# A change to a kernel

A Trainium2 kernel in Tile. Each change is traced through the code before it is run; then its result is given, and at the end why.

## The inputs

The reference program's inputs, by name, type and shape:

~~~text
L0_attn_x: float32 [16, 512, 128]
L0_attn_k1: float32 [16, 128]
L0_attn_k2: float32 [16, 128]
L0_attn_k3: float32 [16, 128]
L0_attn_a1: float32 [16, 64, 1]
L0_attn_a2: float32 [16, 64, 1]
L0_attn_b1: float32 [16, 64, 1]
L0_attn_b2: float32 [16, 64, 1]
L0_attn_c: float32 [16, 64, 1]
L0_attn_value_weight: float32 [16, 128, 64]
L0_attn_output_weight: float32 [16, 128, 64]
L0_ffn_Wr: float32 [128, 8]
L0_ffn_br: float32 [8]
L0_ffn_W1: float32 [8, 128, 256]
L0_ffn_b1: float32 [8, 256]
L0_ffn_W2: float32 [8, 256, 128]
L0_ffn_b2: float32 [8, 128]
L1_attn_Wqkv: float32 [384, 128]
L1_attn_Wout: float32 [128, 128]
L1_attn_Wpos: float32 [16, 4]
L1_attn_coeffs: float32 [4, 101]
L1_ffn_gate_w: float32 [8, 128]
L1_ffn_shared_gate: float32 [256, 128]
L1_ffn_shared_up: float32 [256, 128]
L1_ffn_shared_down: float32 [128, 256]
L1_ffn_r_gate: float32 [8, 256, 128]
L1_ffn_r_up: float32 [8, 256, 128]
L1_ffn_r_down: float32 [8, 128, 256]
~~~

## The kernel

This version passes the check below. Lines that stand in the diff are not repeated here, as marked.

~~~python
from contextlib import ExitStack
import numpy as np
import concourse.bass as bass
import concourse.tile as tile
from concourse import mybir
from concourse._compat import with_exitstack
# ... lines 7 to 12 stand in the diff
P = 128
B, N, W = 16, 512, 128
NT = N // P
H0, A0, P0 = 16, 64, 64
HA = H0 * A0
E0, F0 = 8, 256
H1, D1 = 16, 8
NG = 4
NFILT, NTAPS, RES = 4, 101, 64
# ... lines 22 to 27 stand in the diff
TWOPI_HI = 6.28125
TWOPI_LO = 0.0019353071795864769
PI_BELOW = 3.1415925
ROUND = 1.5 * 2.0**23
@with_exitstack
def block_kernel(ctx: ExitStack, tc: tile.TileContext, d, out: bass.AP):
    nc = tc.nc
    cp = ctx.enter_context(tc.tile_pool(name="const", bufs=1))
    dp = ctx.enter_context(tc.tile_pool(name="dram", bufs=1, space=bass.MemoryType.DRAM))
    ps = ctx.enter_context(tc.tile_pool(name="ps", bufs=3, space=bass.MemoryType.PSUM))
    psa = ctx.enter_context(tc.tile_pool(name="psa", bufs=2, space=bass.MemoryType.PSUM))
    def pair(name):
        return ps.tile([P, 2, N], F32, tag="pair", name=name)
    def bank(name):
        return psa.tile([P, N], F32, tag="one", name=name)
    def load(name, shape, src=None, pool=cp):
        t = pool.tile(shape, F32, tag=name, name=name)
        nc.sync.dma_start(t, d[name] if src is None else src)
        return t
    ident = cp.tile([P, P], F32, tag="ident", name="ident")
    make_identity(nc, ident)
    ones = cp.tile([P, P], F32, tag="ones", name="ones")
    nc.gpsimd.memset(ones, 1.0)
    tri = cp.tile([P, P], F32, tag="tri", name="tri")
    nc.gpsimd.affine_select(
# ... lines 53 to 58 stand in the diff
    for i in range(2):
        v = cp.tile([P, NT, H1 * VW + 32 - VW], F32, tag=f"vaug{i}", name=f"vaug{i}")
        nc.gpsimd.memset(v, 0.0)
        for t in range(NT):
            nc.gpsimd.memset(
                v[:, t, : H1 * VW].rearrange("p (h c) -> p h c", c=VW)[:, :, D1:], 1.0
            )
        vaug.append(v)
        m = cp.tile([P, NT, P], F32, tag=f"mpad{i}", name=f"mpad{i}")
        nc.gpsimd.memset(m, 0.0)
        mpad.append(m)
    p1 = cp.tile([P, NT, H0], F32, tag="p1", name="p1")
    p2e = cp.tile([P, NT, H0], F32, tag="p2e", name="p2e")
    bias = cp.tile([P, H1, BIASW], F32, tag="bias", name="bias")
    bias16 = bias.bitcast(BF16)
    ident16 = cp.tile([P, P], BF16, tag="ident16", name="ident16")
    nc.vector.tensor_copy(ident16, ident)
    def clip(dst, src):
        nc.vector.tensor_scalar(dst, src, -20.0, 20.0, ALU.max, ALU.min)
    with tc.tile_pool(name="setup", bufs=1) as sp:
        ab = load("ab", [P, 4, 8], pool=sp)
        lin = load("lin", [P, N], d["lin"].partition_broadcast(P), pool=sp)
        cblk = load("cblk", [P, 8, H0], pool=sp)
        taps = load("taps", [NTAPS, NFILT], pool=sp)
        fir = load("fir", [NTAPS, RES], pool=sp)
        wpos = load("wpos", [NFILT, H1], pool=sp)
        dist = load("dist", [RES, 2 * N], pool=sp)
        k3 = load("k3", [P, 3 * H0])
        vw = load("vw", [P, HA])
        ow = load("ow", [P, HA // P, W])
# ... lines 89 to 107 stand in the diff
            for half in range(2):
                arg = sp.tile([P, 4, N], F32, tag="arg", name=f"arg{which}{half}", bufs=2)
                for c in range(4):
                    j = 4 * half + c
                    nc.vector.tensor_scalar(
                        arg[:, c, :], lin, ab[:, which, j : j + 1],
                        ab[:, 2 + which, j : j + 1], ALU.mult, ALU.add,
                    )
                turns = sp.tile([P, 4, N], F32, tag="turns", name=f"turns{which}{half}")
                nc.vector.tensor_scalar(turns, arg, INV2PI, ROUND, ALU.mult, ALU.add)
                nc.vector.tensor_scalar(turns, turns, ROUND, None, ALU.subtract)
                for part in (TWOPI_HI, TWOPI_LO):
                    nc.vector.scalar_tensor_tensor(
                        arg, turns, -part, arg, ALU.mult, ALU.add
                    )
                nc.vector.tensor_scalar(arg, arg, -PI_BELOW, PI_BELOW, ALU.max, ALU.min)
                sn = sp.tile([P, 4, N], F32, tag="sn", name=f"sn{which}{half}", bufs=2)
                nc.scalar.activation(sn, arg, AF.Sin)
                sines.append(sn)
            for t in range(NT):
                for j in range(8):
                    nc.tensor.matmul(
                        acc[:, t * H0 : (t + 1) * H0],
                        sines[j // 4][:, j % 4, t * P : (t + 1) * P],
                        cblk[:, j, :],
                        start=(j == 0), stop=(j == 7),
                    )
            av = acc[:, : NT * H0].rearrange("p (t h) -> p t h", h=H0)
            if which == 0:
                nc.vector.tensor_copy(p1, av)
            else:
                clip(p2e, av)
                nc.scalar.activation(p2e, p2e, AF.Exp)
        t1 = bank("fir_ps")
        nc.tensor.matmul(t1[:NFILT, :RES], taps, fir, start=True, stop=True)
        s1 = sp.tile([NFILT, RES], F32, tag="s1", name="s1")
        nc.vector.tensor_copy(s1, t1[:NFILT, :RES])
        t2 = bank("mix_ps")
        nc.tensor.matmul(t2[:RES, :H1], s1, wpos, start=True, stop=True)
        s2 = sp.tile([RES, H1], F32, tag="s2", name="s2")
        nc.vector.tensor_copy(s2, t2[:RES, :H1])
        s3 = sp.tile([H1, 2 * N], F32, tag="s3", name="s3")
        for half in range(2):
            t3 = bank(f"dist_ps{half}")
            nc.tensor.matmul(
                t3[:H1, :], s2, dist[:, half * N : (half + 1) * N], start=True, stop=True
            )
            nc.vector.tensor_copy(s3[:, half * N : (half + 1) * N], t3[:H1, :])
        line = dp.tile([H1, 2 * N], F32, tag="line", name="line")
        nc.sync.dma_start(line, s3)
        flip = sp.tile([P, P], F32, tag="flip", name="flip")
        nc.gpsimd.affine_select(
            out=flip, in_=ones, compare_op=ALU.is_equal, fill=0.0, base=1 - P,
            pattern=[[1, P]], channel_multiplier=1,
        )
        for h in range(H1):
            slid = sp.tile([P, BIASW], F32, tag="slid", name=f"slid{h}", bufs=3)
            nc.sync.dma_start(
                slid,
                bass.AP(line.tensor, line.offset + h * 2 * N, [[1, P], [1, BIASW]]),
            )
            for half in range(2):
                cut = slice(half * BIASW // 2, (half + 1) * BIASW // 2)
                t4 = bank(f"turn_ps{h}_{half}")
                nc.tensor.matmul(
                    t4[:, : BIASW // 2], flip, slid[:, cut], start=True, stop=True
                )
                nc.vector.tensor_copy(bias[:, h, cut], t4[:, : BIASW // 2])
    wp = ctx.enter_context(tc.tile_pool(name="work", bufs=2))
# ... lines 177 to 183 stand in the diff
    def tok(ap):
        return ap.rearrange("p (t w) -> p t w", w=W)
    def col(t):
        return slice(t * P, (t + 1) * P)
    def layernorm(x, name):
        st = small("st", f"st_{name}", NT, 6)
        mv = small("mv", f"mv_{name}", NT, 2)
        for t in range(NT):
            nc.vector.bn_stats(st[:, t, :], x[:, t, :])
            nc.vector.bn_aggr(mv[:, t, :], st[:, t, :])
        rs = small("rs", f"rs_{name}", NT)
        nc.gpsimd.tensor_scalar(rs, mv[:, :, 1], EPS, None, ALU.add)
        nc.gpsimd.tensor_tensor(rs, rs, mhalf, ALU.pow)
        for t in range(NT):
            nc.vector.tensor_scalar(
                x[:, t, :], x[:, t, :], mv[:, t, 0:1], rs[:, t : t + 1],
                ALU.subtract, ALU.mult,
            )
    def transposed(x, name):
# ... lines 203 to 229 stand in the diff
        for t in range(NT):
            nc.tensor.matmul(scv[:, t, :], xt[:, col(t)], k3, start=True, stop=True)
        ex = small("ex", f"ex_{b}", NT, 48)
        nc.vector.tensor_tensor(ex[:, :, :H0], scv[:, :, :H0], p1, ALU.add)
        nc.vector.tensor_copy(ex[:, :, H0:], scv[:, :, H0:])
        clip(ex, ex)
        nc.scalar.activation(ex, ex, AF.Exp)
        e, dg, xg = ex[:, :, :H0], ex[:, :, H0 : 2 * H0], ex[:, :, 2 * H0 :]
        ce = bank(f"ce_{b}")
        cev = ce[:, : NT * H0].rearrange("p (t h) -> p t h", h=H0)
        for t in range(NT):
            for s in range(t + 1):
                nc.tensor.matmul(
                    cev[:, t, :], tri if s == t else ones, e[:, s, :],
                    start=(s == 0), stop=(s == t),
                )
        gg = small("gg", f"gg_{b}", NT, H0)
        nc.vector.tensor_tensor(gg, p2e, xg, ALU.mult)
        den = small("den", f"den_{b}", NT, H0)
        nc.vector.tensor_tensor(den, cev, gg, ALU.mult)
        nc.vector.tensor_tensor(den, den, dg, ALU.add)
        nc.vector.reciprocal(den, den)
        nc.vector.tensor_tensor(gg, gg, den, ALU.mult)
        own = small("own", f"own_{b}", NT, H0)
        nc.vector.reciprocal(own, e)
        nc.vector.tensor_tensor(own, own, dg, ALU.mult)
        nc.vector.tensor_tensor(own, own, den, ALU.mult)
        y = bank(f"y0_{b}")
        carry = None
        def heads(s, t):
            return s[:, t, :].unsqueeze(2).to_broadcast([P, H0, A0])
        def split(s):
            return s.rearrange("p f (h a) -> p (f h) a", a=A0)
        def sums(t):
            nonlocal carry
            n = f"{b}_{t}"
            pv = pair(f"pv_{n}")
            for hf in range(2):
                nc.tensor.matmul(
                    pv[:, hf, :], xt[:, col(t)], vw[:, hf * N : (hf + 1) * N],
                    start=True, stop=True,
                )
            ev = wide2("w2", f"ev_{n}")
            nc.vector.tensor_tensor(split(ev), split(pv), heads(e, t), ALU.mult)
            cum = pair(f"cum_{n}")
            for hf in range(2):
                nc.tensor.matmul(cum[:, hf, :], tri, ev[:, hf, :], start=True, stop=(t == 0))
                if t:
                    nc.tensor.matmul(
                        cum[:, hf, :], ones, carry[:, hf, :], start=False, stop=True
                    )
            if t == 0:
                carry = ev
            elif t == 1:
                s = wide2("carry", f"carry_{n}", 1)
                nc.gpsimd.tensor_tensor(s, carry, ev, ALU.add)
                carry = s
            elif t == 2:
                nc.gpsimd.tensor_tensor(carry, carry, ev, ALU.add)
            self_ = wide2("w2", f"self_{n}")
            nc.gpsimd.tensor_tensor(split(self_), split(ev), heads(own, t), ALU.mult)
            return cum, self_
        def mixed(t, cum, self_):
            n = f"{b}_{t}"
            o = wide2("w2", f"o0_{n}")
            nc.vector.tensor_tensor(split(o), split(cum), heads(gg, t), ALU.mult)
            nc.vector.tensor_tensor(o, o, self_, ALU.add)
            po = pair(f"po_{n}")
            for hf in range(2):
                for c in range(4):
                    nc.tensor.transpose(po[:, hf, col(c)], o[:, hf, col(c)], ident)
            ot = wide2("w2", f"ot0_{n}")
            nc.scalar.copy(ot, po)
            for hf in range(2):
                for c in range(4):
                    nc.tensor.matmul(
                        y[:, col(t)], ot[:, hf, col(c)], ow[:, 4 * hf + c, :],
                        start=(hf == 0 and c == 0), stop=(hf == 1 and c == 3),
# ... lines 308 to 365 stand in the diff
        pv = bank(f"pv1_{b}")
        for t in range(NT):
            nc.tensor.matmul(pv[:, col(t)], xt[:, col(t)], wv, start=True, stop=True)
        nc.scalar.copy(
# ... lines 370 to 376 stand in the diff
            nc.tensor.matmul(pq[:, 0, :], wq[:, g, :], xt, start=True, stop=True)
            nc.tensor.matmul(pq[:, 1, :], wk[:, g, :], xt, start=True, stop=True)
            q = wide("q", f"q_{n}")
            nc.scalar.activation(q, pq[:, 0, :], AF.Copy, scale=D1 ** -0.5)
            k = wide("k", f"k_{n}")
            nc.scalar.activation(k, pq[:, 1, :], AF.Identity, bias=kone)
            qr = wp.tile([P, N], BF16, tag="qr", name=f"qr_{n}")
            nc.scalar.copy(qr, q)
            kr = wp.tile([P, N], BF16, tag="kr", name=f"kr_{n}")
            nc.scalar.copy(kr, k)
            return q, k, qr, kr
        def maxima(g, it, qr, kr):
            u = (NT - 1 - it) * P
            top = mpad[g % 2].rearrange("p t (j c) -> p t j c", c=32)[:, it, :, D1]
            for jp in range(2):
                s = pair(f"s_{b}_{g}_{it}_{jp}")
                for i in range(2):
                    nc.tensor.matmul(
                        s[:, i, :], ident16, bias16[:, 4 * g + 2 * jp + i, 2 * u + 1 : 2 * (u + N) : 2],
                        start=True, stop=False,
                    )
                for i in range(2):
                    r = slice(64 * jp + 32 * i, 64 * jp + 32 * i + 32)
                    nc.tensor.matmul(
                        s[:, i, :], qr[r, col(it)], kr[r, :], start=False, stop=True
                    )
                nc.vector.tensor_reduce(
                    top[:, 2 * jp : 2 * jp + 2], s, AX.X, ALU.max, negate=True
                )
        def shifted(g, q):
            pm = bank(f"pm_{b}_{g}")
            for it in range(NT):
                nc.tensor.transpose(pm[:, col(it)], mpad[g % 2][:, it, :], ident)
            nc.vector.tensor_tensor(q, q, pm, ALU.add)
        def weighted(g, jt, q, k, acc):
            u = (NT - 1 - jt) * P
            s = [pair(f"st_{b}_{g}_{jt}_{jp}") for jp in range(2)]
            for jp in (1, 0):
                for i in range(2):
                    r = slice(64 * jp + 32 * i, 64 * jp + 32 * i + 32)
                    nc.tensor.matmul(
                        s[jp][:, i, :], k[r, col(jt)], q[r, :], start=True, stop=True
                    )
            p = []
            for jp in range(2):
                h = 4 * g + 2 * jp
                p.append(wide2("w2", f"p_{b}_{g}_{jt}_{jp}"))
                nc.vector.tensor_tensor(p[jp], s[jp], bias[:, h : h + 2, u : u + N], ALU.add)
                nc.scalar.activation(p[jp], p[jp], AF.Exp)
            for j in range(4):
                h = 4 * g + j
                nc.tensor.matmul(
                    acc[32 * j : 32 * j + 32, :], va[:, jt, h * VW : h * VW + 32],
                    p[j // 2][:, j % 2, :],
                    start=(jt == 0), stop=(jt == NT - 1),
                )
        def normalised(g, acc):
# ... lines 434 to 440 stand in the diff
            rc = small("rc", f"rc_{n}", NT, 4)
            nc.vector.reciprocal(rc, puv[:, :, :, D1])
            nc.vector.tensor_tensor(
                o[:, :, 32 * g : 32 * g + 32].rearrange("p t (j c) -> p t j c", c=D1),
                puv[:, :, :, :D1],
                rc.unsqueeze(3).to_broadcast([P, NT, 4, D1]),
                ALU.mult,
            )
# ... lines 449 to 454 stand in the diff
            acc = bank(f"av_{b}_{g}")
            for t in range(NT):
# ... lines 457 to 462 stand in the diff
        ot = transposed(o, f"o1_{b}")
        y = bank(f"y1_{b}")
# ... lines 465 to 520 stand in the diff
    return t.reshape(W, NG, P)
def _layouts(v):
    pre0, pre1 = "L0_attn_", "L1_attn_"
    f0, f1 = "L0_ffn_", "L1_ffn_"
    x = v[pre0 + "x"]
    wqkv = v[pre1 + "Wqkv"]
    cblk = np.zeros((2, P0, 8, H0), np.float32)
    b2 = np.zeros((NT, 32, NT, W), np.float32)
    for t in range(NT):
        b2[t, :E0, t] = v[f0 + "b2"]
    for h in range(H0):
        cblk[h % 2, :, h // 2, h] = v[pre0 + "c"][h, :, 0]
    ramp = np.linspace(0.0, 1.0, RES, dtype=np.float32)
    fir = np.zeros((NTAPS, RES), np.float32)
    for t in range(RES):
        fir[t, t:] = ramp[: RES - t]
    away = np.abs(np.arange(2 * N) - (N - 1)).astype(np.float32) / np.float32(N - 1)
    at = np.clip(np.round(away * np.float32(RES - 1)).astype(np.int32), 0, RES - 1)
    dist = (np.arange(RES)[:, None] == at[None, :]).astype(np.float32)
    kone = np.zeros((NG, 32, 1), np.float32)
    kone[:, D1] = 1.0
    def up(routed, shared):
        return np.concatenate([routed, shared[None]]).transpose(2, 0, 1)
    down = np.concatenate([v[f1 + "r_down"], v[f1 + "shared_down"][None]])
    return {
        "x": x.reshape(B * N, W),
        "xt": x.reshape(B * N, W).T,
        "ab": np.stack(
            [v[pre0 + k].reshape(8, P).T for k in ("a1", "a2", "b1", "b2")], axis=1
        ),
        "lin": np.linspace(0.0, 1.0, N, dtype=np.float32),
        "cblk": cblk.reshape(P, 8, H0),
        "k3": np.concatenate([v[pre0 + k] for k in ("k1", "k2", "k3")]).T,
        "vw": v[pre0 + "value_weight"].transpose(1, 0, 2).reshape(W, HA),
        "ow": v[pre0 + "output_weight"].transpose(0, 2, 1).reshape(HA // P, P, W).transpose(1, 0, 2),
        "taps": v[pre1 + "coeffs"].T,
        "fir": fir,
        "wpos": v[pre1 + "Wpos"].T,
        "dist": dist,
        "wr": v[f0 + "Wr"],
        "br": v[f0 + "br"],
        "rev": np.arange(E0, 0, -1).astype(np.float32),
        "w1": v[f0 + "W1"].transpose(1, 0, 2),
        "b1": v[f0 + "b1"].reshape(2 * E0, P).T,
        "w2": v[f0 + "W2"].reshape(2 * E0, P, W).transpose(1, 0, 2),
        "b2": b2.reshape(P, NT, W),
        "wq": _pad_heads(wqkv[:W]),
        "wk": _pad_heads(wqkv[W : 2 * W]),
        "wv": wqkv[2 * W :].T,
        "wo": v[pre1 + "Wout"].T,
        "kone": kone.reshape(P, 1),
        "gw": v[f1 + "gate_w"].T,
        "wg": up(v[f1 + "r_gate"], v[f1 + "shared_gate"]),
        "wu": up(v[f1 + "r_up"], v[f1 + "shared_up"]),
        "wd": down.transpose(0, 2, 1).reshape(NC1, P, W).transpose(1, 0, 2),
    }
def kernel(**inputs):
    import concourse.bacc as bacc
    from concourse.bass_utils import run_bass_kernel_spmd
    arrays = _layouts({k: np.asarray(v) for k, v in inputs.items()})
    arrays = {k: np.ascontiguousarray(a) for k, a in arrays.items()}
    nc = bacc.Bacc("TRN2", target_bir_lowering=False, num_devices=1)
    d = {
        k: nc.dram_tensor(f"in_{k}", a.shape, F32, kind="ExternalInput").ap()
        for k, a in arrays.items()
    }
    out = nc.dram_tensor("out", (B, N, W), F32, kind="ExternalOutput").ap()
    with tile.TileContext(nc) as tc:
        block_kernel(tc, d, out)
    r = run_bass_kernel_spmd(nc, [{f"in_{k}": a for k, a in arrays.items()}], core_ids=[0])
    return r.results[0]["out"]
~~~

## The check

Each version is built for the chip and then run in the instruction-level simulator with its race detector on. The run must end, and the outputs must be finite and agree with the reference within bounds. A version can fail by a data race, a semaphore race, a deadlock, NaN or inf, wrong values, a read of memory that it has not written, or a refusal by the build. The simulator fills memory that was never written with NaN and refuses most reads of bytes that still belong to an earlier tile. Tile gives a tile its slot at its first write; tiles of one tag take their slots in the order in which the code first writes them, while other ready work may be reordered; a deadlock over slots is found when the kernel is built. The race detector takes semaphore waits and drains, with what follows from them, as order. Queue order serves between TensorE's matmuls and transposes, except in the row-tile case below; on another engine it does not order a compute instruction's write after an earlier compute instruction's read, whatever the distance. It also counts as data races, when nothing orders them, two engines on one PSUM bank and 32-partition quadrant, reads included; two matmuls from different row tiles of one tiling mode into one bank and quadrant; and two Pool instructions in which different Q7 cores both read or both write the same 16 partitions, the cores being counted from each operand's start partition. A wait on an engine's compute instruction covers its earlier compute instructions. Most reads of SBUF or PSUM bytes last written under another tensor's name are refused, padding included.

## Change 1, to the kernel above

~~~diff
--- before.py
+++ after.py
@@ -7,6 +7,7 @@
 from concourse.masks import make_identity
 F32 = mybir.dt.float32
 BF16 = mybir.dt.bfloat16
+I32 = mybir.dt.int32
 AF = mybir.ActivationFunctionType
 ALU = mybir.AluOpType
 AX = mybir.AxisListType
@@ -22,6 +23,12 @@
 E1, F1 = 8, 256
 NC1 = 2 * (E1 + 1)
 BIASW = N + (NT - 1) * P
+CHUNKS = (4, 4, 4, 4)
+CT = 4 * NT
+SLOTS = CT + 7
+ROW0 = 2 * F0 + 2 + W
+ROW1 = 3 * F1
+BESIDE = 1.6
 VW = 9
 EPS = 1e-5
 INV2PI = 0.15915494309189535
@@ -53,6 +60,27 @@
         out=tri, in_=ones, compare_op=ALU.is_ge, fill=0.0, base=0,
         pattern=[[1, P]], channel_multiplier=-1,
     )
+    stri = cp.tile([P, P], F32, tag="stri", name="stri")
+    nc.gpsimd.affine_select(
+        out=stri, in_=ones, compare_op=ALU.is_ge, fill=0.0, base=-1,
+        pattern=[[1, P]], channel_multiplier=-1,
+    )
+    fresh = cp.tile([P, E0, CT], F32, tag="fresh", name="fresh")
+    nc.gpsimd.memset(fresh, 1.0)
+    nc.gpsimd.memset(fresh[:, :, 0:1], 0.0)
+    siota = cp.tile([P, SLOTS], F32, tag="siota", name="siota")
+    nc.gpsimd.iota(
+        siota, [[1, SLOTS]], base=0, channel_multiplier=0,
+        allow_small_or_imprecise_dtypes=True,
+    )
+    rowof = []
+    for n_exp in (E0, E1 + 1):
+        r = cp.tile([P, 1], F32, tag=f"rowof{n_exp}", name=f"rowof{n_exp}")
+        nc.gpsimd.iota(
+            r, [[0, 1]], base=0, channel_multiplier=n_exp,
+            allow_small_or_imprecise_dtypes=True,
+        )
+        rowof.append(r)
     mhalf = cp.tile([P, NT], F32, tag="mhalf", name="mhalf")
     nc.gpsimd.memset(mhalf, -0.5)
     vaug, mpad = [], []
@@ -89,19 +117,45 @@
         wr = load("wr", [P, E0])
         br = load("br", [P, E0], d["br"].partition_broadcast(P))
         rev = load("rev", [P, E0], d["rev"].partition_broadcast(P))
-        w1 = load("w1", [P, E0, F0])
-        b1 = load("b1", [P, 2 * E0])
-        w2 = load("w2", [P, 2 * E0, W])
-        b2 = load("b2", [P, NT, W])
         wq = load("wq", [P, NG, P])
         wk = load("wk", [P, NG, P])
         wv = load("wv", [P, W])
         wo = load("wo", [P, W])
         kone = load("kone", [P, 1])
         gw = load("gw", [P, E1])
-        wg = load("wg", [P, E1 + 1, F1])
-        wu = load("wu", [P, E1 + 1, F1])
-        wd = load("wd", [P, NC1, W])
+        wg = load("wg", [P, F1], d["wg"][:, E1, :])
+        wu = load("wu", [P, F1], d["wu"][:, E1, :])
+        wd = load("wd", [P, 2, W], d["wd"][:, 2 * E1 :, :])
+        tab0 = dp.tile([P, E0, ROW0], F32, tag="tab0", name="tab0")
+        nc.sync.dma_start(tab0[:, :, :F0], d["w1"])
+        nc.sync.dma_start(
+            tab0[:, :, F0 : 2 * F0], d["w2"].rearrange("p (e c) w -> p e (c w)", c=2)
+        )
+        nc.sync.dma_start(
+            tab0[:, :, 2 * F0 : 2 * F0 + 2], d["b1"].rearrange("p (e c) -> p e c", c=2)
+        )
+        nc.sync.dma_start(
+            tab0[:, :, 2 * F0 + 2 :], d["b2"][:E0, 0, :].partition_broadcast(P)
+        )
+        tab1 = dp.tile([P, E1 + 1, ROW1], F32, tag="tab1", name="tab1")
+        nc.sync.dma_start(tab1[:, :, :F1], d["wg"])
+        nc.sync.dma_start(tab1[:, :, F1 : 2 * F1], d["wu"])
+        nc.sync.dma_start(
+            tab1[:, :, 2 * F1 :], d["wd"].rearrange("p (e c) w -> p e (c w)", c=2)
+        )
+        zero = sp.tile([P, SLOTS, W], F32, tag="zero", name="zero")
+        nc.gpsimd.memset(zero, 0.0)
+        tokens, results = [], []
+        for which in range(2):
+            for c, ns in enumerate(CHUNKS):
+                shape = [(ns * NT + 7) * P, W]
+                name = f"{which}_{c}"
+                t = dp.tile(shape, F32, tag=f"tokens{name}", name=f"tokens{name}")
+                nc.sync.dma_start(
+                    t.rearrange("(s p) w -> p s w", p=P), zero[:, : ns * NT + 7, :]
+                )
+                tokens.append(t)
+                results.append(dp.tile(shape, F32, tag=f"results{name}", name=f"results{name}"))
         for which in range(2):
             acc = bank(f"phase{which}")
             sines = []
@@ -177,7 +231,7 @@
     sm = ctx.enter_context(tc.tile_pool(name="small", bufs=2))
     def wide(tag, name, bufs=2):
         return wp.tile([P, N], F32, tag=tag, name=name, bufs=bufs)
-    def wide2(tag, name, bufs=9, dtype=F32):
+    def wide2(tag, name, bufs=8, dtype=F32):
         return wp.tile([P, 2, N], dtype, tag=tag, name=name, bufs=bufs)
     def small(tag, name, *shape):
         return sm.tile([P, *shape], F32, tag=tag, name=name)
@@ -203,27 +257,113 @@
         pt = bank(f"pt_{name}")
         for t in range(NT):
             nc.tensor.transpose(pt[:, col(t)], x[:, t, :], ident)
-        xt = wide("xt", f"xt_{name}", 4)
+        xt = wide("w1", f"xt_{name}", 9)
         nc.scalar.copy(xt, pt)
         return xt
-    def one_hot(lg, name):
-        m = small("m", f"m_{name}", NT)
+    def run(name, *shape, dtype=F32):
+        return sm.tile([P, *shape], dtype, tag="run", name=name, bufs=9)
+    def route(lg, which, c):
+        nt = CHUNKS[c] * NT
+        ns = nt + 7
+        n = f"{which}_{c}"
+        def wider(ap, *shape):
+            return ap.to_broadcast([P, *shape])
+        m = sm.tile([P, nt], F32, tag="m", name=f"m_{n}")
         nc.vector.tensor_reduce(m, lg, AX.X, ALU.max)
-        oh = small("oh", f"oh_{name}", NT, 32)
-        nc.gpsimd.memset(oh, 0.0)
-        at = oh[:, :, :E0]
+        oh = run(f"oh_{n}", nt, E0)
+        nc.vector.tensor_tensor(oh, lg, wider(m.unsqueeze(2), nt, E0), ALU.is_equal)
+        nc.vector.tensor_tensor(oh, oh, wider(rev.unsqueeze(1), nt, E0), ALU.mult)
+        f = sm.tile([P, nt], F32, tag="f", name=f"f_{n}")
+        nc.vector.tensor_reduce(f, oh, AX.X, ALU.max)
+        nc.vector.tensor_tensor(oh, oh, wider(f.unsqueeze(2), nt, E0), ALU.is_equal)
+        rank = bank(f"rank_{n}")
+        flat = oh.rearrange("p t e -> p (t e)")
+        nc.tensor.matmul(rank[:, : nt * E0], stri, flat, start=True, stop=True)
+        nc.tensor.matmul(
+            rank[:, 256 : 256 + nt * E0], ones, flat, start=True, stop=True
+        )
+        cnt = run(f"cnt_{n}", E0, nt)
+        nc.vector.tensor_copy(
+            cnt, rank[:, 256 : 256 + nt * E0].rearrange("p (t e) -> p e t", e=E0)
+        )
+        upto = run(f"upto_{n}", E0, nt)
+        nc.vector.tensor_tensor_scan(
+            upto.rearrange("p e t -> p (e t)"),
+            fresh[:, :, :nt].rearrange("p e t -> p (e t)") if nt == CT else
+            fresh[:, :, :nt],
+            cnt.rearrange("p e t -> p (e t)"), 0.0, ALU.mult, ALU.add,
+        )
+        size = sm.tile([P, E0], F32, tag="size", name=f"size_{n}")
+        nc.vector.tensor_scalar(
+            size, upto[:, :, nt - 1], 63.5, 1.0 / P, ALU.add, ALU.mult
+        )
+        nc.vector.tensor_scalar(size, size, ROUND, None, ALU.add)
+        nc.vector.tensor_scalar(size, size, ROUND, None, ALU.subtract)
+        end = sm.tile([P, E0], F32, tag="end", name=f"end_{n}")
+        nc.vector.tensor_tensor_scan(end, ones[:, :E0], size, 0.0, ALU.mult, ALU.add)
+        past = sm.tile([P, ns, E0], F32, tag="past", name=f"past_{n}", bufs=1)
         nc.vector.tensor_tensor(
-            at, lg, m.unsqueeze(2).to_broadcast([P, NT, E0]), ALU.is_equal
-        )
+            past, wider(siota[:, :ns].unsqueeze(2), ns, E0),
+            wider(end.unsqueeze(1), ns, E0), ALU.is_ge,
+        )
+        of = sm.tile([P, ns], F32, tag="of", name=f"of_{n}")
+        nc.vector.tensor_reduce(of, past, AX.X, ALU.add)
+        nc.vector.tensor_scalar(
+            of, of, float(E0 - 1), rowof[which][:, 0:1], ALU.min, ALU.add
+        )
+        rows = sm.tile([P, ns], I32, tag="rows", name=f"rows_{n}")
+        nc.vector.tensor_copy(rows, of)
+        nc.vector.tensor_tensor(end, end, size, ALU.subtract)
+        nc.vector.tensor_scalar(end, end, float(P), None, ALU.mult)
+        nc.vector.tensor_tensor(upto, upto, cnt, ALU.subtract)
+        nc.vector.tensor_tensor(upto, upto, wider(end.unsqueeze(2), E0, nt), ALU.add)
+        at = run(f"at_{n}", nt, E0)
         nc.vector.tensor_tensor(
-            at, at, rev.unsqueeze(1).to_broadcast([P, NT, E0]), ALU.mult
-        )
-        f = small("f", f"f_{name}", NT)
-        nc.vector.tensor_reduce(f, at, AX.X, ALU.max)
-        nc.vector.tensor_tensor(
-            at, at, f.unsqueeze(2).to_broadcast([P, NT, E0]), ALU.is_equal
-        )
-        return m, oh
+            at, rank[:, : nt * E0].rearrange("p (t e) -> p t e", e=E0),
+            upto.rearrange("p e t -> p t e"), ALU.add,
+        )
+        nc.vector.tensor_tensor(at, at, oh, ALU.mult)
+        nc.vector.tensor_reduce(f, at, AX.X, ALU.add)
+        place = sm.tile([P, nt], I32, tag="place", name=f"place_{n}", bufs=3)
+        nc.vector.tensor_copy(place, f)
+        return m, place, rows
+    def indirect(out=None, to=None, in_=None, of=None):
+        nc.gpsimd.indirect_dma_start(
+            out, bass.IndirectOffsetOnAxis(to, 0) if to is not None else None,
+            in_, bass.IndirectOffsetOnAxis(of, 0) if of is not None else None,
+        )
+    def slots(which, c, rows, width, table, expert):
+        ns = CHUNKS[c] * NT + 7
+        src, dst = (
+            t[len(CHUNKS) * which + c].rearrange("(s p) w -> p s w", p=P)
+            for t in (tokens, results)
+        )
+        for s0 in range(0, ns, 4):
+            k = min(4, ns - s0)
+            n = f"{which}_{c}_{s0}"
+            xq = wp.tile([P, NT, W], F32, tag="w1", name=f"xq_{n}", bufs=9)
+            nc.sync.dma_start(xq[:, :k, :], src[:, s0 : s0 + k, :])
+            ws = []
+            for s in range(s0, s0 + k):
+                w = wp.tile([P, ROW1], F32, tag="ws", name=f"ws_{which}_{c}_{s}", bufs=6)
+                indirect(out=w[:, :width], in_=table, of=rows[:, s : s + 1])
+                ws.append(w)
+            pt = bank(f"pts_{n}")
+            for s in range(k):
+                nc.tensor.transpose(pt[:, col(s)], xq[:, s, :], ident)
+            xqt = wide("w1", f"xqt_{n}", 9)
+            nc.scalar.copy(xqt[:, : k * P], pt[:, : k * P])
+            yield
+            yq = wp.tile([P, NT, W], F32, tag="w1", name=f"yq_{n}", bufs=9)
+            yield from expert(k, xqt, ws, yq, n)
+            nc.sync.dma_start(dst[:, s0 : s0 + k, :], yq[:, :k, :])
+    def down(py, k, h, ws, off):
+        for s in range(k):
+            for c in range(2):
+                nc.tensor.matmul(
+                    py[:, col(s)], h[:, c, col(s)], ws[s][:, off + c * W : off + (c + 1) * W],
+                    start=(c == 0), stop=(c == 1),
+                )
     def attention0(b, x, xt):
         sc = bank(f"sc_{b}")
         scv = sc[:, : NT * 48].rearrange("p (t k) -> p t k", k=48)
@@ -308,58 +448,66 @@
                     )
         ahead = sums(0)
         for t in range(NT):
+            yield
             now, ahead = ahead, sums(t + 1) if t + 1 < NT else None
+            yield
             mixed(t, *now)
         nc.vector.tensor_tensor(x, x, tok(y), ALU.add)
-    def mixture0(b, x):
-        xt = transposed(x, f"m0_{b}")
-        lg = bank(f"lg0_{b}")
-        lgv = lg[:, : NT * E0].rearrange("p (t e) -> p t e", e=E0)
-        for t in range(NT):
-            nc.tensor.matmul(lgv[:, t, :], xt[:, col(t)], wr, start=True, stop=True)
-        l = small("l", f"l_{b}", NT, E0)
-        nc.vector.tensor_tensor(l, lgv, br.unsqueeze(1).to_broadcast([P, NT, E0]), ALU.add)
-        m, oh = one_hot(l, f"m0_{b}")
+    def mixture0(c, xs, lg):
+        n = f"m0_{c}"
+        m, place, rows = route(lg, 0, c)
+        nt = CHUNKS[c] * NT
+        for i, x in enumerate(xs):
+            for t in range(NT):
+                indirect(
+                    out=tokens[c], to=place[:, NT * i + t : NT * i + t + 1], in_=x[:, t, :]
+                )
+            yield
+        ex = run(f"l_{n}", nt, E0)
         nc.vector.tensor_tensor(
-            l, l, m.unsqueeze(2).to_broadcast([P, NT, E0]), ALU.subtract
-        )
-        nc.scalar.activation(l, l, AF.Exp)
-        pm = small("pm", f"pm_{b}", NT)
-        nc.vector.tensor_reduce(pm, l, AX.X, ALU.add)
-        nc.vector.reciprocal(pm, pm)
-        nc.vector.tensor_tensor(
-            oh[:, :, :E0], oh[:, :, :E0], pm.unsqueeze(2).to_broadcast([P, NT, E0]), ALU.mult
-        )
-        pt = bank(f"oht_{b}")
-        nc.tensor.transpose(pt[:, :P], oh.rearrange("p t e -> p (t e)"), ident)
-        oht = sm.tile([P, P], F32, tag="oht", name=f"ohts_{b}", bufs=1)
-        nc.scalar.copy(oht, pt[:, :P])
-        pb = bank(f"pb_{b}")
-        nc.tensor.matmul(pb, oht, b2.rearrange("p t w -> p (t w)"), start=True, stop=True)
-        nc.vector.tensor_tensor(x, x, tok(pb), ALU.add)
-        for ex in range(E0):
-            h = wide2("w2", f"h0_{b}_{ex}")
-            ph = pair(f"ph_{b}_{ex}")
-            for c in range(2):
-                nc.tensor.matmul(ph[:, c, :], w1[:, ex, col(c)], xt, start=True, stop=True)
-                nc.scalar.activation(
-                    h[:, c, :], ph[:, c, :], AF.Relu, bias=b1[:, 2 * ex + c : 2 * ex + c + 1]
-                )
-            pick(x, h, w2, ex, oh, f"{b}_{ex}")
-    def pick(x, h, wd_, ex, oh, n):
-        py = bank(f"py_{n}")
-        for t in range(NT):
-            for c in range(2):
-                nc.tensor.matmul(
-                    py[:, col(t)], h[:, c, col(t)], wd_[:, 2 * ex + c, :],
-                    start=(c == 0), stop=(c == 1),
-                )
-        for t in range(NT):
-            nc.vector.scalar_tensor_tensor(
-                x[:, t, :], py[:, col(t)],
-                0.5 if oh is None else oh[:, t, ex : ex + 1],
-                x[:, t, :], ALU.mult, ALU.add,
-            )
+            ex, lg, m.unsqueeze(2).to_broadcast([P, nt, E0]), ALU.subtract
+        )
+        nc.scalar.activation(ex, ex, AF.Exp)
+        nc.vector.tensor_reduce(m, ex, AX.X, ALU.add)
+        nc.vector.reciprocal(m, m)
+        yield
+        def expert(k, xqt, ws, yq, n):
+            ph = pair(f"ph_{n}")
+            for s in range(k):
+                for f in range(2):
+                    nc.tensor.matmul(
+                        ph[:, f, col(s)], ws[s][:, col(f)], xqt[:, col(s)],
+                        start=True, stop=True,
+                    )
+            h = wide2("w2", f"h0_{n}")
+            for s in range(k):
+                for f in range(2):
+                    nc.scalar.activation(
+                        h[:, f, col(s)], ph[:, f, col(s)], AF.Relu,
+                        bias=ws[s][:, 2 * F0 + f : 2 * F0 + f + 1],
+                    )
+            yield
+            py = bank(f"py_{n}")
+            down(py, k, h, ws, F0)
+            for s in range(k):
+                nc.vector.tensor_tensor(
+                    yq[:, s, :], py[:, col(s)], ws[s][:, 2 * F0 + 2 : ROW0], ALU.add
+                )
+            yield
+        yield from slots(0, c, rows, ROW0, tab0.rearrange("p e r -> (p e) r"), expert)
+        for i, x in enumerate(xs):
+            yg = wp.tile([P, NT, W], F32, tag="w1", name=f"yg_{n}_{i}", bufs=9)
+            for t in range(NT):
+                indirect(
+                    out=yg[:, t, :], in_=results[c], of=place[:, NT * i + t : NT * i + t + 1]
+                )
+            for t in range(NT):
+                nc.vector.scalar_tensor_tensor(
+                    x[:, t, :], yg[:, t, :], m[:, NT * i + t : NT * i + t + 1],
+                    x[:, t, :], ALU.mult, ALU.add,
+                )
+            layernorm(x, f"1_{c}_{i}")
+            yield
     def attention1(b, x):
         xt = transposed(x, f"a1_{b}")
         va = vaug[b % 2]
@@ -370,7 +518,7 @@
             va[:, :, : H1 * VW].rearrange("p t (h c) -> p t h c", c=VW)[:, :, :, :D1],
             pv.rearrange("p (t h c) -> p t h c", t=NT, c=D1),
         )
-        o = wp.tile([P, NT, W], F32, tag="mid", name=f"o1_{b}", bufs=1)
+        o = wp.tile([P, NT, W], F32, tag="w1", name=f"o1_{b}", bufs=9)
         def queries(g):
             n = f"{b}_{g}"
             pq = pair(f"pq_{n}")
@@ -434,7 +582,7 @@
             n = f"{b}_{g}"
             us = wide("us", f"us_{n}", 1)
             nc.scalar.copy(us, acc)
-            pu = bank(f"pu_{n}")
+            pu = acc
             for it in range(NT):
                 nc.tensor.transpose(pu[:, col(it)], us[:, col(it)], ident)
             puv = pu.rearrange("p (t j c) -> p t j c", j=4, c=32)
@@ -449,6 +597,7 @@
         ahead = queries(0)
         for it in range(NT):
             maxima(0, it, *ahead[2:])
+            yield
         shifted(0, ahead[0])
         for g in range(NG):
             now, ahead = ahead, queries(g + 1) if g + 1 < NG else None
@@ -457,6 +606,7 @@
                 weighted(g, t, *now[:2], acc)
                 if ahead:
                     maxima(g + 1, t, *ahead[2:])
+                yield
             if ahead:
                 shifted(g + 1, ahead[0])
             normalised(g, acc)
@@ -465,56 +615,134 @@
         for t in range(NT):
             nc.tensor.matmul(y[:, col(t)], ot[:, col(t)], wo, start=True, stop=True)
         nc.vector.tensor_tensor(x, x, tok(y), ALU.add)
-    def mixture1(b, x):
-        xt = transposed(x, f"m1_{b}")
-        lg = bank(f"lg1_{b}")
-        lgv = lg[:, : NT * E1].rearrange("p (t e) -> p t e", e=E1)
-        for t in range(NT):
-            nc.tensor.matmul(lgv[:, t, :], xt[:, col(t)], gw, start=True, stop=True)
-        l = small("l", f"l1_{b}", NT, E1)
-        nc.vector.tensor_copy(l, lgv)
-        m, oh = one_hot(l, f"m1_{b}")
-        nc.vector.tensor_scalar(oh, oh, 0.5, None, ALU.mult)
+    def swiglu(pg, pu, k, name):
+        h = wide2("w2", f"h1_{name}")
+        w = slice(0, k * P)
+        nc.scalar.activation(h[:, :, w], pg[:, :, w], AF.Tanh, scale=0.5)
+        nc.vector.scalar_tensor_tensor(
+            h[:, :, w], h[:, :, w], 1.0, pg[:, :, w], ALU.add, ALU.mult
+        )
+        nc.vector.tensor_tensor(h[:, :, w], h[:, :, w], pu[:, :, w], ALU.mult)
+        return h
+    def mixture1(c, b0, xs, lg):
+        n = f"m1_{c}"
+        m, place, rows = route(lg, 1, c)
         nc.scalar.activation(m, m, AF.Tanh, scale=0.5)
         nc.vector.tensor_scalar(m, m, 0.5, 0.5, ALU.mult, ALU.add)
-        xs = wp.tile([P, NT, W], F32, tag="mid", name=f"xs_{b}", bufs=1)
-        for t in range(NT):
-            nc.vector.tensor_scalar(xs[:, t, :], x[:, t, :], m[:, t : t + 1], None, ALU.mult)
-        xst = transposed(xs, f"xs_{b}")
-        for ex in (E1, *range(E1)):
-            src = xt if ex == E1 else xst
-            h = wide2("w2", f"h1_{b}_{ex}")
-            pg = pair(f"pg_{b}_{ex}")
-            pu = pair(f"pup_{b}_{ex}")
-            for c in range(2):
-                nc.tensor.matmul(pg[:, c, :], wg[:, ex, col(c)], src, start=True, stop=True)
-            for c in range(2):
-                nc.tensor.matmul(pu[:, c, :], wu[:, ex, col(c)], src, start=True, stop=True)
-            th = wide2("w2", f"th_{b}_{ex}")
-            nc.scalar.activation(th, pg, AF.Tanh, scale=0.5)
-            nc.vector.scalar_tensor_tensor(th, th, 1.0, pg, ALU.add, ALU.mult)
-            nc.vector.tensor_tensor(h, th, pu, ALU.mult)
-            pick(x, h, wd, ex, None if ex == E1 else oh, f"1_{b}_{ex}")
+        for i, x in enumerate(xs):
+            scaled = wp.tile([P, NT, W], F32, tag="w1", name=f"xs_{n}_{i}", bufs=9)
+            nc.gpsimd.tensor_tensor(
+                scaled, x,
+                m[:, NT * i : NT * i + NT].unsqueeze(2).to_broadcast([P, NT, W]), ALU.mult,
+            )
+            for t in range(NT):
+                indirect(
+                    out=tokens[len(CHUNKS) + c],
+                    to=place[:, NT * i + t : NT * i + t + 1], in_=scaled[:, t, :],
+                )
+            yield
+        for i, x in enumerate(xs):
+            xt = transposed(x, f"{n}_{i}")
+            pg, pu = pair(f"pg_{n}_{i}"), pair(f"pu_{n}_{i}")
+            for w, ph in ((wg, pg), (wu, pu)):
+                for f in range(2):
+                    nc.tensor.matmul(ph[:, f, :], w[:, col(f)], xt, start=True, stop=True)
+            h = swiglu(pg, pu, NT, f"{n}_{i}")
+            yield
+            py = bank(f"pys_{n}_{i}")
+            for t in range(NT):
+                for f in range(2):
+                    nc.tensor.matmul(
+                        py[:, col(t)], h[:, f, col(t)], wd[:, f, :],
+                        start=(f == 0), stop=(f == 1),
+                    )
+            nc.vector.scalar_tensor_tensor(x, tok(py), 0.5, x, ALU.mult, ALU.add)
+            yield
+        def expert(k, xqt, ws, yq, n):
+            pg, pu = pair(f"pg_{n}"), pair(f"pu_{n}")
+            for off, ph in ((0, pg), (F1, pu)):
+                for s in range(k):
+                    for f in range(2):
+                        nc.tensor.matmul(
+                            ph[:, f, col(s)], ws[s][:, off + f * P : off + (f + 1) * P],
+                            xqt[:, col(s)], start=True, stop=True,
+                        )
+            h = swiglu(pg, pu, k, n)
+            yield
+            py = bank(f"py_{n}")
+            down(py, k, h, ws, 2 * F1)
+            nc.scalar.activation(yq[:, :k, :], tok(py)[:, :k, :], AF.Copy, scale=0.5)
+            yield
+        yield from slots(1, c, rows, ROW1, tab1.rearrange("p e r -> (p e) r"), expert)
+        for i, x in enumerate(xs):
+            yg = wp.tile([P, NT, W], F32, tag="w1", name=f"yg_{n}_{i}", bufs=9)
+            for t in range(NT):
+                indirect(
+                    out=yg[:, t, :], in_=results[len(CHUNKS) + c],
+                    of=place[:, NT * i + t : NT * i + t + 1],
+                )
+            nc.vector.tensor_tensor(x, x, yg, ALU.add)
+            layernorm(x, f"3_{c}_{i}")
+            nc.sync.dma_start(xout[b0 + i], x)
+            yield
     xin = d["x"].rearrange("(b t p) w -> b p t w", t=NT, p=P)
     xout = out.rearrange("b (t p) w -> b p t w", p=P)
-    def fetch(b):
-        xt = wide("xt", f"xt0_{b}", 4)
-        nc.sync.dma_start(xt, d["xt"][:, b * N : (b + 1) * N])
-        x = wp.tile([P, NT, W], F32, tag="x", name=f"x_{b}", bufs=3)
-        nc.sync.dma_start(x, xin[b])
-        return x, xt
-    ahead = fetch(0)
-    for b in range(B):
-        (x, xt), ahead = ahead, fetch(b + 1) if b + 1 < B else None
-        attention0(b, x, xt)
-        layernorm(x, f"0_{b}")
-        mixture0(b, x)
-        layernorm(x, f"1_{b}")
-        attention1(b, x)
-        layernorm(x, f"2_{b}")
-        mixture1(b, x)
-        layernorm(x, f"3_{b}")
-        nc.sync.dma_start(xout[b], x)
+    def logits(x, w, dst, name):
+        xt = transposed(x, name)
+        lg = bank(f"lg_{name}")
+        lgv = lg[:, : NT * E0].rearrange("p (t e) -> p t e", e=E0)
+        for t in range(NT):
+            nc.tensor.matmul(lgv[:, t, :], xt[:, col(t)], w, start=True, stop=True)
+        if w is wr:
+            nc.vector.tensor_tensor(
+                dst, lgv, br.unsqueeze(1).to_broadcast([P, NT, E0]), ALU.add
+            )
+        else:
+            nc.vector.tensor_copy(dst, lgv)
+    def first(c, b0, xs):
+        lg = sm.tile([P, CHUNKS[c] * NT, E0], F32, tag="lg", name=f"lg0_{c}", bufs=3)
+        for i in range(CHUNKS[c]):
+            b = b0 + i
+            xt = wide("w1", f"xt0_{b}", 9)
+            nc.sync.dma_start(xt, d["xt"][:, b * N : (b + 1) * N])
+            x = wp.tile([P, NT, W], F32, tag="x", name=f"x_{b}", bufs=12)
+            nc.sync.dma_start(x, xin[b])
+            xs.append(x)
+            yield from attention0(b, x, xt)
+            layernorm(x, f"0_{b}")
+            logits(x, wr, lg[:, NT * i : NT * i + NT, :], f"l0_{b}")
+            yield
+        yield from mixture0(c, xs, lg)
+    def second(c, b0, xs, lg):
+        for i, x in enumerate(xs):
+            yield from attention1(b0 + i, x)
+            layernorm(x, f"2_{b0 + i}")
+            logits(x, gw, lg[:, NT * i : NT * i + NT, :], f"l1_{b0 + i}")
+            yield
+    def steps(*parts):
+        for part in parts:
+            yield from part
+    starts = [sum(CHUNKS[:c]) for c in range(len(CHUNKS))]
+    held = [[] for _ in CHUNKS]
+    for _ in first(0, 0, held[0]):
+        pass
+    beside = []
+    for c, b0 in enumerate(starts):
+        lg = sm.tile([P, CHUNKS[c] * NT, E1], F32, tag="lg", name=f"lg1_{c}", bufs=3)
+        if c + 1 < len(CHUNKS):
+            beside.append(first(c + 1, starts[c + 1], held[c + 1]))
+        other = steps(*beside)
+        due = 0.0
+        for _ in second(c, b0, held[c], lg):
+            due += BESIDE
+            while due >= 1.0:
+                next(other, None)
+                due -= 1.0
+        for _ in other:
+            pass
+        beside = [mixture1(c, b0, held[c], lg)]
+    for _ in steps(*beside):
+        pass
 def _pad_heads(w):
     t = np.zeros((W, H1, 32), np.float32)
     t[:, :, :D1] = w.T.reshape(W, H1, D1)
~~~

### Trace

1. The hunks, in order.
- Constants: `I32`, `CHUNKS` (four chunks of 4 batches), `CT` = 16, `SLOTS` = 23, row widths, and `BESIDE = 1.6`.
- New const tiles: `stri`, `fresh`, `siota`, `rowof`.
- The weights move into DRAM tables `tab0` and `tab1`. `tokens` buffers are zero-filled and `results` buffers are added.
- `wide2` drops from 9 to 8 bufs. Tag "w1" (9 bufs) takes over from "xt" and "mid".
- `route`, `indirect`, `slots` and `down` replace `one_hot` and `pick`, using tags "run", "m", "f", "rows", "place" and "ws".
- `attention0` becomes a generator with two yields per t.
- `mixture0` works per chunk, with gather and scatter.
- `attention1`: `o` goes under "w1", `pu = acc`, and there are yields in the maxima loop and in the weighted loop.
- `mixture1` works per chunk. The driver interleaves `second` with `other`.

2. Table and routing operands. `tab0` columns are 256 + 256 + 2 + 128 = 642 = `ROW0`, and `ROW1` is 768. The flattened row is p * n_exp + e, which matches `rowof` with `channel_multiplier=n_exp` plus the expert number. Rank columns are 0..127 and 256..383 of one 512-column bank. Each matmul there is a complete group that never accumulates, so the second `start=True` clearing bits costs nothing. Closed by `start=True, stop=True` on both.

3. Slot capacity. Sixteen tiles of 128 tokens, rounded up per expert, need at most 16 + 7 = 23 slots of 128, which is `ns`. `tokens` is zero-filled over all ns slots and `results` is stored over all ns slots by `dst[:, s0 : s0 + k, :]`, k = 4,...,4,3. Every row that is gathered is therefore written first, under that name.

4. PSUM tag "one", two bufs. Does holding `y0` across yields starve `pm`? At a yield in `attention0`, `y` can hold one bank. In `second`, `acc` holds the other when `shifted(g + 1)` asks for `pm`. `normalised(g, acc)` stands after it, but with `pu = acc` it takes no new bank and does not depend on `pm`, so it can be scheduled as other ready work and release `acc`. No cycle is shown by these lines.

5. PSUM tag "pair", three bufs of two banks: 6 banks, with 2 more for "one". In `attention0` the line `now, ahead = ahead, sums(t + 1) if t + 1 < NT else None` sits between two yields. Call them A_t and B_t. At B_t, for t = 0, 1, 2, both cum_t and cum_{t+1} have been written and neither has been read. The only reader of `cum` is `nc.vector.tensor_tensor(split(o), split(cum), heads(gg, t), ALU.mult)` in `mixed`, after the yield. So two of the three slots are held there.

6. Which `second` step runs at such a point? `first(0)` is drained alone. In c = 0, `other` is `first(1)`, whose yields per batch are A0, B0, A1, B1, A2, B2, A3, B3, then one after logits. With `due += BESIDE`, the total of `next` calls after k steps is floor(1.6k), barring rounding:

| k | 1 | 2 | 3 | 4 | 5 |
|---|---|---|---|---|---|
| total | 1 | 3 | 4 | 6 | 8 |

Steps 1 to 4 of `second` are `maxima(0, it, ...)`. After step 4 the other part stands at its sixth yield, B2: cum_4_2 and cum_4_3 are live. Float rounding does not reach this: 4 steps give 6.4.

7. Step 5 resumes after the maxima loop: `shifted(0)`, `queries(1)`, then `acc` and `weighted(0, 0, ...)`. The `pq` pair takes the third slot and is freed by its scalar reads into q and k. In `weighted`, two pairs are made and first written by `for jp in (1, 0):`, so st_..._1 comes first and takes the third slot. st_..._0 then needs a fourth.

8. Can any of the three be released before st_0 is written?
- st_1 is released by the vector add into `p[1]`. That add is the first write of `p[1]`, tag "w2", and the loop `for jp in range(2)` first writes `p[0]` before it. Tiles of one tag are first written in code order, so `p[1]` waits for `p[0]`.
- `p[0]` is first written by the add that reads `s[0]`, which is st_0 itself.
- cum_2 is released by the write of `o0_4_2`, in `mixed(2)`. That tile is also `wide2("w2", ...)`, and in the code it comes after `p[0]` and `p[1]`, so it waits for `p[0]` too.
- cum_3 is released by `o0_4_3`, later still in the same tag.

9. The cycle: st_0 waits for a pair slot. The slots belong to cum_2, cum_3 and st_1. Each of their readers is a first write of a "w2" tile ordered after `p[0]`, and `p[0]` waits for st_0. Can reordering break it? Reordering covers other ready work, and none of these readers may pass `p[0]` in tag "w2". Free "w2" slots do not help, since the order and not the count blocks.

10. Does the version before have the same hazard? There `attention0` ended before `attention1` began, so no `cum` was live: st_1 and st_0 took two of three slots, and order (1, 0) was harmless. The interleave makes it fatal.

11. Remaining places. Tag "x" with 12 bufs: `steps` finishes `mixture1(c - 1)` before `first(c + 1)`, so 8 to 12 tiles live; it fits. Tag "lg": at most two live of three. Tag "ws": four per group of six. `zero` is 23 * 512 = 11776 bytes in the setup pool, released with it. Net work growth is a few KiB after about 42 KiB of weights leave; the full total is not formed here. Indirect DMA is issued from gpsimd, as the Trainium skill's DMA page has it for indirect transfers. The `pu = acc` transposes follow the read `nc.scalar.copy(us, acc)`, an ordering through a tile that Tile tracks.

12. Weighing. Nothing found above is a value or race fault. The slot cycle of step 9 lies on every schedule, since it rests on first-write order in tags "pair" and "w2", and is met when slots are assigned, before any simulation. The forecast is a deadlock over PSUM pair slots, found while the kernel is built.

Verdict before the run: it deadlocks (chance of passing: 6 in 100).

### Result

The version deadlocked.

~~~text
DeadlockException: Deadlock detected!
Tile x_12_11528 (needed by I-11529, InstDMACopy from kernel.py::709) is waiting for a slot of tag 'x' of pool 'work' (bufs=12); all of that tag's slots are held by x_0_469, x_10_7786, x_11_8123, x_1_674, x_2_879, x_3_1084, x_4_1891, x_5_2234, x_6_2606, x_7_2998, x_8_7016, x_9_7359.
Tile st_0_0_0_0_2073 (needed by I-2077, InstMatmult from kernel.py::565) is waiting for a slot of tag 'pair' of pool 'ps' (bufs=3); all of that tag's slots are held by cum_4_2_2001, cum_4_3_2048, st_0_0_0_1_2074.
If the tiles on a line above must be live at the same time, raise bufs= for their tag or give some of them another tag.
  line 816, in kernel: with tile.TileContext(nc) as tc:
~~~

## Trying a fix

Steps 5 to 9 found this: `cum_4_2`, `cum_4_3` and `st_0_0_0_1` hold all three "pair" slots while `st_0_0_0_0` waits. Writing `st_0` first lets the `p[0]` add free its slot for `st_1`. The "x" line names an incidental waiter.

~~~diff
--- before.py
+++ after.py
@@ -560,5 +560,5 @@
             u = (NT - 1 - jt) * P
             s = [pair(f"st_{b}_{g}_{jt}_{jp}") for jp in range(2)]
-            for jp in (1, 0):
+            for jp in range(2):
                 for i in range(2):
                     r = slice(64 * jp + 32 * i, 64 * jp + 32 * i + 32)
~~~

The score pairs now follow the order of `p[0]` and `p[1]`, so one free "pair" slot serves both while two `cum` tiles stay live. No space or value changes, and bank reuse across row tiles is ordered through the vector read. The "one" banks held by `y` and `acc` still drain through `normalised`. The remaining risk is a second fault behind the first, in routing. Chance of passing: 88 in 100.

The patched version passed the check.

The pass confirms that no second deadlock, race or wrong value lay behind the first; the patched version was not run on a chip. The patch cures the cycle and keeps all of the change. While two `cum` tiles are live it gives up an overlap: the `st_1` matmuls wait for the add into `p[0]`. "held by `y` and `acc` still drain through `normalised`" is true of `acc` alone; `y` drains through the add into `x`.

## Why change 1 failed

The rule that decides the case is given with the check: tiles of one tag are first written in the order in which the code writes them. It binds "pair" and "w2" at once, and `weighted` wrote its score tiles in one order and the results that read them in the other.

Before the change `attention0` ended before `attention1` began. No `cum` was live in `weighted`, so both score tiles had a slot and the reversed order did no harm.

On a chip. The build stops while the instructions are being ordered, so no program exists and nothing reaches a chip.

The trace in hindsight. Steps 6 and 8 decided it, and both hold: the count of `next` calls placed the other part before `mixed(2, ...)`, and the order of first writes in "w2" tied up every release.

The patched version also settles what the stall had left open. Step 4's view of the "one" banks and step 11's conclusion that tag "x" fits hold through a whole run, so the wait for an "x" slot was only downstream. Step 11's count of 8 to 12 live "x" tiles is loose: in code order at most 8 are live, and the 12 in the message were held because loads had been scheduled ahead. The space total fits as well.

To carry over. When two code paths are interleaved with yields, list the tiles unread at each yield, and check whether the tile that each reader first writes shares a tag with the other path. Code order within that shared tag can close a slot cycle even with its slots free. Within one path, writing tiles in the order in which their readers first write their results can let each tile free its slot for the next.
